# Moving the shared-expert scale preparation and the gate-logit drain from the batch after the last into the last attention batch

A Trainium2 kernel in raw Bass, reviewed for correctness before it was run.

## The reference

~~~python
import numpy as np
import jax
import jax.numpy as jnp
def _softmax(x, axis=-1):
    return jax.nn.softmax(x, axis=axis)
def _gelu(x):
    return jax.nn.gelu(x, approximate=True)
def _silu(x):
    return jax.nn.silu(x)
def _sigmoid(x):
    return jax.nn.sigmoid(x)
def _layernorm(x, axis=-1, eps=1e-05):
    m = jnp.mean(x, axis=axis, keepdims=True)
    v = jnp.var(x, axis=axis, keepdims=True)
    return (x - m) / jnp.sqrt(v + eps)
def _scatter_add(tgt, idx, src, axis=0):
    return tgt.at[idx].add(src)
def _segment_sum(src, seg, n):
    return jax.ops.segment_sum(src, seg, n)
kernel_name = 'mk_seq_preln_d1_jaxref_r4_b359d8'
def setup_inputs(seed: int=0):
    np.random.seed(seed)
    _w = jnp.asarray
    def _L0_attn_setup():
        import jax, jax.numpy as jnp
        import numpy as np
        import math
        N_HEAD = 16
        ROPE_BASE = 10000.0
        def _rope_as_in_source(x):
            B, H, T, hd = x.shape
            theta = 1.0 / ROPE_BASE ** (jnp.arange(0, hd, 2, dtype=jnp.float32) / hd)
            ang = jnp.arange(H, dtype=jnp.float32)[:, None] * theta[None, :]
            cos = jnp.cos(ang)[None, :, None, :]
            sin = jnp.sin(ang)[None, :, None, :]
            xr = x.reshape(B, H, T, hd // 2, 2)
            out = jnp.stack([xr[..., 0] * cos - xr[..., 1] * sin, xr[..., 1] * cos + xr[..., 0] * sin], axis=-1)
            return out.reshape(B, H, T, hd)
        key = jax.random.key(seed)
        ks = jax.random.split(key, 5)
        B, T, C = (2, 512, 256)
        s = 0.02
        return {'x': jax.random.normal(ks[0], (B, T, C), dtype=jnp.float32), 'W_attn': jax.random.normal(ks[1], (C, 3 * C), dtype=jnp.float32) * s, 'b_attn': jnp.zeros((3 * C,), dtype=jnp.float32), 'W_proj': jax.random.normal(ks[2], (C, C), dtype=jnp.float32) * s, 'b_proj': jnp.zeros((C,), dtype=jnp.float32)}
    _L0_attn_in = _L0_attn_setup()
    def _L0_ffn_setup():
        import jax, jax.numpy as jnp
        import numpy as np
        EPS = 1e-05
        LN_EPS = 1e-05
        NUM_EXPERTS = 8
        TOP_K = 2
        HIDDEN = 256
        INTER = 512
        def _swiglu(x, wg, wu, wd):
            return jax.nn.silu(x @ wg) * (x @ wu) @ wd
        key = jax.random.key(seed)
        ks = jax.random.split(key, 10)
        B, S, H, I, E = (8, 1024, HIDDEN, INTER, NUM_EXPERTS)
        std_h = 1.0 / np.sqrt(H)
        std_i = 1.0 / np.sqrt(I)
        return {'x': jax.random.normal(ks[0], (B, S, H), dtype=jnp.float32), 'ln_scale': jnp.ones((H,), dtype=jnp.float32), 'ln_bias': jnp.zeros((H,), dtype=jnp.float32), 'gate_w': jax.random.normal(ks[1], (E, H), dtype=jnp.float32) * 0.01, 'Wg': jax.random.normal(ks[2], (E, H, I), dtype=jnp.float32) * std_h, 'Wu': jax.random.normal(ks[3], (E, H, I), dtype=jnp.float32) * std_h, 'Wd': jax.random.normal(ks[4], (E, I, H), dtype=jnp.float32) * std_i, 'sWg': jax.random.normal(ks[5], (H, I), dtype=jnp.float32) * std_h, 'sWu': jax.random.normal(ks[6], (H, I), dtype=jnp.float32) * std_h, 'sWd': jax.random.normal(ks[7], (I, H), dtype=jnp.float32) * std_i}
    _L0_ffn_in = _L0_ffn_setup()
    _d = {'L0_attn_x': _L0_attn_in['x'], 'L0_attn_W_attn': _L0_attn_in['W_attn'], 'L0_attn_b_attn': _L0_attn_in['b_attn'], 'L0_attn_W_proj': _L0_attn_in['W_proj'], 'L0_attn_b_proj': _L0_attn_in['b_proj'], 'L0_ffn_ln_scale': _L0_ffn_in['ln_scale'], 'L0_ffn_ln_bias': _L0_ffn_in['ln_bias'], 'L0_ffn_gate_w': _L0_ffn_in['gate_w'], 'L0_ffn_Wg': _L0_ffn_in['Wg'], 'L0_ffn_Wu': _L0_ffn_in['Wu'], 'L0_ffn_Wd': _L0_ffn_in['Wd'], 'L0_ffn_sWg': _L0_ffn_in['sWg'], 'L0_ffn_sWu': _L0_ffn_in['sWu'], 'L0_ffn_sWd': _L0_ffn_in['sWd']}
    _x0 = _d['L0_attn_x']
    _d['L0_attn_x'] = jax.random.normal(jax.random.fold_in(jax.random.key(seed), 1), (16, 512, 256), dtype=_x0.dtype)
    del _x0
    return _d
def reference(L0_attn_x, L0_attn_W_attn, L0_attn_b_attn, L0_attn_W_proj, L0_attn_b_proj, L0_ffn_ln_scale, L0_ffn_ln_bias, L0_ffn_gate_w, L0_ffn_Wg, L0_ffn_Wu, L0_ffn_Wd, L0_ffn_sWg, L0_ffn_sWu, L0_ffn_sWd):
    def _L0_attn_ref(x, W_attn, b_attn, W_proj, b_proj):
        import jax, jax.numpy as jnp
        import numpy as np
        import math
        N_HEAD = 16
        ROPE_BASE = 10000.0
        def _rope_as_in_source(x):
            B, H, T, hd = x.shape
            theta = 1.0 / ROPE_BASE ** (jnp.arange(0, hd, 2, dtype=jnp.float32) / hd)
            ang = jnp.arange(H, dtype=jnp.float32)[:, None] * theta[None, :]
            cos = jnp.cos(ang)[None, :, None, :]
            sin = jnp.sin(ang)[None, :, None, :]
            xr = x.reshape(B, H, T, hd // 2, 2)
            out = jnp.stack([xr[..., 0] * cos - xr[..., 1] * sin, xr[..., 1] * cos + xr[..., 0] * sin], axis=-1)
            return out.reshape(B, H, T, hd)
        B, T, C = x.shape
        H = N_HEAD
        hd = C // H
        qkv = x @ W_attn + b_attn
        q, k, v = jnp.split(qkv, 3, axis=2)
        q = q.reshape(B, T, H, hd).transpose(0, 2, 1, 3)
        k = k.reshape(B, T, H, hd).transpose(0, 2, 1, 3)
        v = v.reshape(B, T, H, hd).transpose(0, 2, 1, 3)
        q = _rope_as_in_source(q)
        k = _rope_as_in_source(k)
        att = jnp.einsum('bhqd,bhkd->bhqk', q, k) * (1.0 / math.sqrt(hd))
        causal = jnp.tril(jnp.ones((T, T), dtype=bool))
        att = jnp.where(causal[None, None, :, :], att, -jnp.inf)
        att = jax.nn.softmax(att, axis=-1)
        y = jnp.einsum('bhqk,bhkd->bhqd', att, v)
        y = y.transpose(0, 2, 1, 3).reshape(B, T, C)
        return y @ W_proj + b_proj
    def _L0_ffn_ref(x, ln_scale, ln_bias, gate_w, Wg, Wu, Wd, sWg, sWu, sWd):
        import jax, jax.numpy as jnp
        import numpy as np
        EPS = 1e-05
        LN_EPS = 1e-05
        NUM_EXPERTS = 8
        TOP_K = 2
        HIDDEN = 256
        INTER = 512
        def _swiglu(x, wg, wu, wd):
            return jax.nn.silu(x @ wg) * (x @ wu) @ wd
        B, S, H = x.shape
        xf = x.reshape(-1, H)
        mu = jnp.mean(xf, axis=-1, keepdims=True)
        var = jnp.var(xf, axis=-1, keepdims=True)
        xn = (xf - mu) * jax.lax.rsqrt(var + LN_EPS) * ln_scale + ln_bias
        logits = xn @ gate_w.T
        probs = jax.nn.softmax(logits, axis=-1)
        tk_probs, tk_idx = jax.lax.top_k(probs, TOP_K)
        tk_probs = tk_probs / (jnp.sum(tk_probs, axis=-1, keepdims=True) + EPS)
        onehot = tk_idx[..., None] == jnp.arange(NUM_EXPERTS)[None, None, :]
        w = jnp.sum(tk_probs[..., None] * onehot.astype(tk_probs.dtype), axis=1)
        out = _swiglu(xf, sWg, sWu, sWd)
        for e in range(NUM_EXPERTS):
            out = out + w[:, e:e + 1] * _swiglu(xf, Wg[e], Wu[e], Wd[e])
        return out.reshape(B, S, H)
    x = L0_attn_x
    x = x + _L0_attn_ref(_layernorm(x, axis=-1), L0_attn_W_attn, L0_attn_b_attn, L0_attn_W_proj, L0_attn_b_proj)
    x = x + _L0_ffn_ref(_layernorm(x, axis=-1), L0_ffn_ln_scale, L0_ffn_ln_bias, L0_ffn_gate_w, L0_ffn_Wg, L0_ffn_Wu, L0_ffn_Wd, L0_ffn_sWg, L0_ffn_sWu, L0_ffn_sWd)
    return x
_drawn_inputs = setup_inputs
def setup_inputs(seed=0):
    import zlib
    import numpy as np
    out = dict(_drawn_inputs(seed))
    spreads = {'L0_attn_b_attn': (0.0, 0.1),
     'L0_attn_b_proj': (0.0, 0.1),
     'L0_ffn_ln_scale': (1.0, 0.2),
     'L0_ffn_ln_bias': (0.0, 0.1)}
    factors = {}
    for name, (base, spread) in spreads.items():
        noise = np.random.default_rng([zlib.crc32(name.encode()), seed]).standard_normal(out[name].shape)
        drawn = base * np.exp(spread * noise) if base else spread * noise
        out[name] = jnp.asarray(drawn.astype(out[name].dtype))
    for name, factor in factors.items():
        out[name] = (out[name] * factor).astype(out[name].dtype)
    return out
~~~

## The kernel before

This version passed the check below.

Parts that the change does not touch are left out, as marked.

~~~python
from contextlib import ExitStack
import numpy as np
import concourse.bass as bass
from concourse import mybir
F32 = mybir.dt.float32
F32R = mybir.dt.float32r
F16 = mybir.dt.float16
BF16 = mybir.dt.bfloat16
I32 = mybir.dt.int32
ALU = mybir.AluOpType
ACT = mybir.ActivationFunctionType
AX_X = mybir.AxisListType.X
RMAX = bass.bass_isa.ReduceOp.max
P = 128
EPS = 1e-5
X_SCALE = 2048.0
SHIFT_UNIT = 32768.0
MASKED = -1e30
ROWS_AHEAD = 4
GATHERED = 8
class Count:
    def __init__(self, sem):
# ... lines 23 to 29 left out
def build(nc, x, w_attn, b_attn, w_proj, b_proj, ln_scale, ln_bias, gate_w, Wg, Wu, Wd, sWg, sWu, sWd, rope, out):
    NTOK, C = x.shape
    T = 512
    NB = NTOK // T
    NT = T // P
    H = 16
    HD = C // H
    GH = 4
    NG = H // GH
    UN = 5
    LOADS = 12 * 16
    MROWS = 2 * 16
    KR = 48
    E = Wg.shape[0]
    HID = Wg.shape[2]
    TILES = NTOK // P
    BLOCKS = (2 * NTOK + E * (P - 1)) // P
    DBL = NTOK // P
    SINGLE = BLOCKS - 2 * DBL
    UNITS = DBL + SINGLE
    APART = DBL // (SINGLE + 1)
    assert SINGLE == E - 1 and DBL == APART * (SINGLE + 1)
    CC, HC = C // P, HID // P
    WG, WU, WD = 0, 2 * CC * HID, 4 * CC * HID
    SLOT = 4 * CC * HID + 2 * HC * C
    def scratch(name, shape, dt):
        return nc.dram_tensor(name, shape, dt, kind="Internal").ap()
# ... lines 57 to 63 left out
    with ExitStack() as ctx:
        def sb(name, shape, dt):
            return ctx.enter_context(nc.sbuf_tensor(name, shape, dt))
        ctx_a = ctx.enter_context(ExitStack())
        def sb_a(name, shape, dt):
            return ctx_a.enter_context(nc.sbuf_tensor(name, shape, dt))
        def sem(name):
            return ctx.enter_context(nc.semaphore(name))
        pair_s = ctx.enter_context(nc.psum_tensor("pair_s", [P, 2, 512], F32))
        pair_t = ctx.enter_context(nc.psum_tensor("pair_t", [P, 2, 512], F32))
        bank = [pair_s[:, 0], pair_s[:, 1], pair_t[:, 0], pair_t[:, 1]]
        bank += [ctx.enter_context(nc.psum_tensor(f"bank{i}", [P, 512], F32)) for i in range(4, 8)]
# ... lines 76 to 200 left out
        blk_wait = sb("blk_wait", [1, 2 * DBL], I32)
        ps_x, ps_l = bank[3], bank[5]
        ps_x16 = ps_x[:].bitcast(F16)
        ps_r = bank[5]
        ps_gate, ps_up, ps_down = (bank[0], bank[2]), (bank[1], bank[7]), (bank[4], bank[6])
        names = ("k_filled const_in w_in x_in0 x_in1 res_in ops0 ops1 qks0 qks1 "
                 "pool_const attn_w qk_topped biascols scales_done "
                 "xn_done shift_done xnT_in xh_done xl_done qk_in qkf_done qkh_done qkl_done v_in v_done "
                 "s_in max_done m_in m_done mrow_in t_in exp_done sel_done pv_in o_done "
                 "ot_in y_done yT_in yT_done pr_in x1_done xb_done "
                 "var_done rstd_done varb_done rstdb_done xf_done hi_done lo_done "
# ... lines 212 to 219 left out
        S = {n: sem(n) for n in names}
# ... lines 221 to 225 left out
        XN_BANK, QK_BANK, V_BANK = (ps_q, ps_y), (ps_s[0], ps_s[1], ps_o, ps_q), ps_t
        LOADS_AT, FIRST_AT, SCALE_AT, SECOND_AT = 2, 8, 17, 18
        EXP_AT, TOTALS_AT, RANKS_AT, SCATTERS_AT = 4, 4, 5, 15
        LAG, MAXIMA, M_ROWS, M_SP, O_OUT = 8, 0, 1, 2, 3
        MIX = (0, 2, 2, 3)
        XN_T, XN_HIGH, XN_LOW = ((0, 1), (0, 2)), ((0, 1), (0, 2)), ((0, 1), (0, 3))
        QK, QK_ROWS = ((0, 4), (1, 4), (2, 4), (3, 1)), ((1, 0), (2, 0), (3, 0), (3, 4))
        QK_HIGH, QK_LOW = ((1, 1), (2, 1), (3, 1), (0, 0)), ((1, 2), (2, 2), (3, 3), (0, 1))
        V_PROJ, V_PROJ_B, VALUES = ((1, 2), (2, 1)), ((1, 3), (2, 1)), ((1, 3), (2, 3))
        QK_STORE, QK_LOAD = ((2, 3), (0, 2)), ((2, 3), (0, 3))
        STATS, VARIANCE, RSTD, SHIFT = ((1, 0), (1, 2)), (1, 4), (1, 4), (2, 1)
        NORMALISE = ((2, 2), (2, 3), (2, 3), (3, 3))
        O_T = ((1, 4), (2, 2), (3, 2), (0, 1))
        DIVIDE = ((2, 1), (2, 2), (3, 2), (0, 2))
        Y_T, Y_OUT = ((2, 3), (0, 3)), ((3, 1), (0, 4))
        PROJ, PROJ_B = ((3, 3), (1, 1)), ((3, 4), (1, 1))
        X_BIAS = ((1, 4), (2, 0), (2, 3), (2, 4))
        X1, X1_STATS, X1_VARIANCE = ((3, 4), (1, 1)), ((0, 0), (1, 2)), ((0, 4), (2, 4))
        RSTD_B, ROWS = ((0, 4), (3, 0)), ((1, 3), (3, 1))
        HIGH, LOW = ((1, 4), (3, 1)), ((2, 0), (3, 3))
        XRES, ROWS_OUT = (1, 2), ((2, 2), (3, 4))
        PREP_MAX, PREP_TOP, PREP_SPREAD, PREP_SCALE, PREP_SUM, PREP_TAKE = (0, 4), (1, 0), (1, 1), (1, 1), (1, 2), (1, 3)
        PREP_HIGH, PREP_LOW = ((1, 2), (1, 3), (1, 4)), ((1, 3), (1, 4), (2, 0))
        def head_lag(table, j):
            return 0 if table[j] >= O_T[0] else 1
        def half_lag(j, *tables):
            lag, before = head_lag(PROJ_B, j), PROJ_B[j]
            for table in tables:
                lag += table[j] < before
                before = table[j]
            assert lag < 2
            return lag
        STEPS = (X1, X1_STATS, X1_VARIANCE, RSTD_B, ROWS, HIGH, LOW, ROWS_OUT)
        def heads_here(at, table, b, prev, prev2):
            return [(j, b - 1 - head_lag(table, j)) for j in range(len(table))
                    if table[j] == at and (prev2 if head_lag(table, j) else prev)]
        def halves_here(at, table, b, prev, prev2):
            before = STEPS[:[table is t for t in STEPS].index(True) + 1]
            return [(j, b - 1 - half_lag(j, *before)) for j in range(2)
                    if table[j] == at and (prev2 if half_lag(j, *before) else prev)]
        def batches(engine, body):
            full = dict(cur=True, prev=True, prev2=True, nxt=True, nxt2=True)
            body(0, 0, **{**full, "prev": False, "prev2": False})
            body(1, 1, **{**full, "prev2": False})
            body(2, 0, **full)
            for b in range(3, NB - 3):
                body(b, b % 2, **full)
            body(NB - 3, 1, **full)
            body(NB - 2, 0, **{**full, "nxt2": False})
            body(NB - 1, 1, **{**full, "nxt2": False, "nxt": False})
            body(NB, 0, cur=False, prev=True, prev2=True, nxt=False, nxt2=False)
            body(NB + 1, 1, cur=False, prev=False, prev2=True, nxt=False, nxt2=False)
        xtr_loaded = [S[f"xtr_in{k}"] for k in range(2)]
        xts_loaded = [S[f"xts_in{k}"] for k in range(4)]
        row_gathered = [S[f"rowg{k}"] for k in range(GATHERED)]
        y_added = [S[f"added{k}"] for k in range(ROWS_AHEAD + 1)]
        y_stored = [S[f"y_st{k}"] for k in range(ROWS_AHEAD)]
        x1_loaded = [S[f"x1t_in{k}"] for k in range(ROWS_AHEAD)]
        scattered = [S[f"scattered{k}"] for k in range(3)]
        xtl_loaded = [S[f"lrow_in{k}"] for k in range(7)]
        N_SH = TILES
        SH_UNITS = TILES // 2
        DRAIN = [(NB, g, s) for g in range(NG) for s in range(UN)][9:] + [
            (NB + 1, g, s) for g in range(NG) for s in range(UN)]
        PAIRS = 2 * (NB - 1)
        assert len(DRAIN) > PAIRS
        def drain_slot(b, g, s):
            return DRAIN.index((b, g, s)) if (b, g, s) in DRAIN else PAIRS + 1
        def columns_of(q):
            return (0, 16) if q == 0 else (6, 16) if q == NB - 1 else (1 + (q - 1) % 5, 16 * ((q - 1) // 5) + 16)
        def expert_parts(n, begin, step):
            return [(m // 3, m % 3) for m in range(step * (n - begin), step * (n - begin) + step) if 0 <= m < 3 * E]
        ORDER = []
        for n in range(DBL):
            d = (n - 1) % DBL
            ORDER.append((d, 2 * d, 2))
            if n % APART == APART - 1 and n < DBL - 1:
                ORDER.append((DBL + n // APART, 2 * DBL + n // APART, 1))
        assert len(ORDER) == UNITS
        BLOCK_AT = [first + t for _, first, n in ORDER for t in range(n)]
        UNIT_AT = [(q, t) for q, (_, _, n) in enumerate(ORDER) for t in range(n)]
# ... lines 307 to 317 left out
        def power_scale(dve, link, r):
            link.link(dve, nc.vector.tensor_scalar(top[:, r], top[:, r], 1e-9, None, ALU.max))
            link.link(dve, nc.vector.tensor_scalar(top[:, r].bitcast(I32), top[:, r].bitcast(I32), 0x7F800000,
                                                   None, ALU.bitwise_and))
            link.link(dve, nc.vector.reciprocal(inv[:, r], top[:, r]))
            link.link(dve, nc.vector.tensor_scalar(wsc[:, r], inv[:, r], 2.0 ** 14, None, ALU.mult))
        def scale_columns(dve, link, r):
            power_scale(dve, link, r)
            nc.vector.tensor_scalar(silu_s[:, r:r + 1], top[:, r, 0:1], 2.0 ** -25, None, ALU.mult)
            nc.vector.tensor_scalar(h_s[:, r:r + 1], inv[:, r, 0:1], 2.0 ** -28, None, ALU.mult)
            link.link(dve, nc.vector.scalar_tensor_tensor(out=y_s[:, r:r + 1], in0=top[:, r, 0:1],
                                                          scalar=2.0 ** -11, in1=top[:, r, 1:2],
                                                          op0=ALU.mult, op1=ALU.mult))
            link.link(dve, nc.vector.tensor_tensor(y_s[:, r:r + 1], y_s[:, r:r + 1], top[:, r, 2:3], ALU.mult))
            nc.vector.tensor_copy(wsc[:, r, 3:4], wsc[:, r, 0:1]).then_inc(S["wlo_done" if r == 0 else "top_in"], 1)
        MATS = ((WG, CC * HID), (WU, CC * HID), (WD, HC * C))
        block = ctx.enter_context(nc.Block())
        @block.sync
        def _(sp):
# ... lines 337 to 393 left out
            def body(b, par, cur, prev, prev2, nxt, nxt2):
# ... lines 395 to 398 left out
                for g in range(NG):
                    G = 4 * b + g
                    has1 = (cur or g < 1) and (prev or g >= 1)
                    for s in range(UN):
                        if s == M_SP and has1:
                            load_shift(G - 1, par if g >= 1 else 1 - par, (g - 1) % 4)
                        for j in range(2):
                            late = QK_LOW[2 * j + 1] < QK[2 * j + 1]
                            n, there = (b, cur and prev) if late else (b + 1, nxt)
                            npar = par if late else 1 - par
                            if there and (g, s) == QK_STORE[j]:
                                store_qk(n, npar, j)
                            piece = UN * g + s - (UN * QK_LOAD[j][0] + QK_LOAD[j][1])
                            if there and 0 <= piece < 6:
                                load_qk(n, npar, j, piece // 2, piece % 2)
                        if prev and (g, s) == XRES:
                            if some(2 * (b - 1)):
                                sp.wait_ge(S["x1_done"], 2 * (b - 1))
                                sp.sem_inc(S["sp_passed"], 1)
                            sp.dma_start(xres[:], xv[b - 1]).then_inc(S["res_in"], 16)
                        for j, bp in halves_here((g, s), ROWS_OUT, b, prev, prev2):
                            store_half(bp, j)
                        if cur and not nxt and s == M_SP + 1:
                            logit_columns(g)
                        if not cur:
                            if prev and (g, s) == (0, M_SP + 1):
                                for q in range(NG, 6):
                                    logit_columns(q)
                            k = drain_slot(b, g, s)
                            if k % 2 == 1 and 6 <= (k + 7) // 2 < NB - 1:
                                logit_columns((k + 7) // 2)
            def logit_columns(q):
                if q == 0:
                    sp.wait_ge(S["xn_done"], NB)
                    sp.wait_ge(S["stats_taken"], NB)
                elif q == 2:
                    sp.wait_ge(S["xnT_in"], 2 * NB)
                elif q in (3, 4):
                    for j in range(2):
                        sp.wait_ge(qk_stored[j], 32 * NB)
                elif q == 5:
                    sp.wait_ge(S["qkl_done"], 4 * NB)
                elif q > 5:
                    sp.wait_ge(S["lg_in"], 2 * (q - 5) + 2)
# ... lines 443 to 446 left out
            batches(sp, body)
            sp.wait_ge(S["lo_done"], 2 * NB)
            for stored in (*x1_stored, *xhl_stored):
                sp.wait_ge(stored, 16 * NB)
            sp.wait_ge(S["lg_in"], PAIRS)
            def columns(u):
                if u >= 6:
# ... lines 454 to 498 left out
        def _(pool):
# ... lines 500 to 540 left out
            def qk_high(n, i):
                pool.wait_ge(S["qkf_done"], 4 * n + i + 1)
                if some(32 * n):
                    pool.wait_ge(qk_stored[i // 2], 32 * n)
# ... lines 545 to 568 left out
            def body(b, par, cur, prev, prev2, nxt, nxt2):
                for g in range(NG):
                    G = 4 * b + g
# ... lines 572 to 599 left out
            batches(pool, body)
            pool.wait_ge(S["lo_done"], 2 * NB)
            for stored in (*x1_stored, *xhl_stored):
                pool.wait_ge(stored, 16 * NB)
            pool.wait_ge(S["lg_in"], PAIRS)
            nc.gpsimd.memset(rhalf[:], -0.5)
            nc.gpsimd.memset(zero_h[:], 0.0)
# ... lines 607 to 624 left out
            nc.gpsimd.iota(iota_u[:, 0:DBL], [[1, DBL]], base=0, channel_multiplier=0,
                           allow_small_or_imprecise_dtypes=True).then_inc(S["bconst"], 1)
            pool.wait_ge(S["bconst"], 2)
            pool.wait_ge(S["route_var"], 1)
# ... lines 629 to 694 left out
        def _(act):
# ... lines 696 to 709 left out
            def qk_rows(n, i, src=ps_q):
# ... lines 711 to 713 left out
                nc.scalar.activation(qkf[:, i % 2, :], src[:], ACT.Identity,
                                     bias=bcol[:, i:i + 1]).then_inc(S["qkf_done"], 1)
            def first_high(i):
                act.wait_ge(S["qk_in"], i + 1)
                nc.scalar.activation(qkh[:, i, :], QK_BANK[i][:], ACT.Identity,
                                     bias=bcol[:, i:i + 1]).then_inc(S["qkf_done"], 1)
            def prologue():
                for t in range(NT):
# ... lines 722 to 753 left out
            def body(b, par, cur, prev, prev2, nxt, nxt2):
                for g in range(NG):
                    G = 4 * b + g
                    has1 = (cur or g < 1) and (prev or g >= 1)
                    has2 = (cur or g < 2) and (prev or g >= 2)
                    for s in range(UN):
# ... lines 760 to 775 left out
                        if nxt2:
                            for t in range(NT):
                                if (g, s) == NORMALISE[t]:
                                    normalise(b + 2, par, t)
                        if nxt:
                            for c in range(2):
                                if (g, s) == XN_HIGH[c]:
                                    xn_high(b + 1, c)
                            for i in range(4):
                                if (g, s) == QK_ROWS[i] and QK_ROWS[i] >= QK[i]:
                                    qk_rows(b + 1, i)
                        for j, bp in heads_here((g, s), Y_OUT, b, prev, prev2):
                            k = 2 * bp + j
                            act.wait_ge(S["yT_in"], k + 1)
                            if some(k):
                                act.wait_ge(S["pr_in"], k)
                            nc.scalar.copy(y_t[:].rearrange("p t c n -> p (t c n)"),
                                           ps_y[:]).then_inc(S["yT_done"], 1)
                        for j, bp in halves_here((g, s), HIGH, b, prev, prev2):
                            residual_high(bp, j)
                        if not cur and prev and (g, s) in PREP_HIGH:
                            m = PREP_HIGH.index((g, s))
                            off, n = MATS[m]
                            act.wait_ge(S["top_in"], 1)
                            nc.scalar.activation(wsh[:, off:off + n], shared_raw[:, off // 2:off // 2 + n], ACT.Copy,
                                                 scale=wsc[:, 1, m:m + 1]).then_inc(S["shsplit_done"], 1)
            batches(act, body)
            def load_matrices(n):
                if n == 0:
                    act.wait_ge(S["lg_in"], TILES // 2)
                    act.wait_ge(S["u_in"], 4)
                    act.wait_ge(S["lo_done"], 2 * NB)
                    for stored in (*x1_stored, *xhl_stored):
                        act.wait_ge(stored, 16 * NB)
                else:
                    act.wait_ge(S["w_exp"], 32 * n)
# ... lines 812 to 870 left out
        def _(dve):
# ... lines 872 to 897 left out
            def first_low(i):
                dve.wait_ge(S["qkf_done"], i + 1)
                nc.vector.scalar_tensor_tensor(out=qkl[:, i, :], in0=QK_BANK[i][:], scalar=bcol[:, i:i + 1],
                                               in1=qkh[:, i, :], op0=ALU.add,
                                               op1=ALU.subtract).then_inc(S["qkl_done"], 1)
            def values(n, par, j, src=ps_q):
# ... lines 904 to 906 left out
                for t in range(2):
                    last = nc.vector.tensor_tensor(
                        v_op[:, par, 2 * j + t, :, 0:HD],
                        src[:, 256 * t:256 * t + 256].rearrange("p (h d) -> p h d", d=HD),
                        bvb[:].rearrange("p (h d) -> p h d", d=HD), ALU.add)
                last.then_inc(S["v_done"], 1)
            def prologue():
                nc.vector.memset(k_op[:], -SHIFT_UNIT).then_inc(S["k_filled"], 1)
# ... lines 915 to 972 left out
            def row_max(G, g, u):
# ... lines 974 to 984 left out
                else:
                    last = nc.vector.tensor_reduce(dst[:, :, :, 1],
                                                   pair_s[:].rearrange("p a (c n) -> p a c n", c=2), AX_X, ALU.max)
                last.then_inc(S["max_done"], 1)
            def divide(bp, q):
                k = 4 * bp + q
# ... lines 991 to 1036 left out
            def prepare_maxima():
                dve.wait_ge(S["shw_in"], 48)
                dve.wait_ge(S["misc_in"], 48)
                link.link(dve, nc.vector.memset(top[:], 0.0))
                nc.vector.tensor_reduce(top[:, 1, 0:3], shared_raw.rearrange("p (m n) -> p m n", m=3), AX_X,
                                        ALU.max, apply_absolute_value=True)
                for k in range(2):
                    for c in range(CC):
                        last = nc.vector.tensor_scalar(gs_t[:, CC * k + c], gate_t[:, c], lns[:, k, c:c + 1], None,
                                                       ALU.mult)
                link.link(dve, last)
                nc.vector.tensor_reduce(top[:, 2, 0:1], gs_t[:, 0:CC], mybir.AxisListType.XY, ALU.max,
                                        apply_absolute_value=True).then_inc(S["gprep"], 1)
            def peaks(n, turn, place):
                dve.wait_ge(S["peak_in"], turn)
                link.link(dve, nc.vector.tensor_reduce(peak[0:n, 0:1], place[0:n, 0:P], AX_X, ALU.max))
                nc.vector.tensor_scalar(peak[0:n, 1:1 + n], ident[0:n, 0:n], peak[0:n, 0:1], None, ALU.mult
                                        ).then_inc(S["peak_out"], 1)
            def prepare_scales():
                dve.wait_ge(S["topped"], 1)
                link.link(dve, nc.vector.tensor_copy(top[:, 1:3].rearrange("p r k -> p (r k)"), bank[1][:, P:P + 8]))
                scale_columns(dve, link, 1)
                power_scale(dve, link, 2)
                nc.vector.tensor_scalar(lg_s[:], top[:, 2, 0:1], 2.0 ** -25, None, ALU.mult)
                link.link(dve, nc.vector.tensor_scalar(gate_hl[:, 0], gs_t[:, 0:CC], wsc[:, 2, 0:1], None,
                                                       ALU.mult))
                nc.vector.scalar_tensor_tensor(out=gate_hl[:, 1], in0=gs_t[:, 0:CC], scalar=wsc[:, 2, 0:1],
                                               in1=gate_hl[:, 0], op0=ALU.mult, op1=ALU.subtract
                                               ).then_inc(S["top_in"], 1)
            def prepare_sums():
                dve.wait_ge(S["gsum"], 1)
                nc.vector.tensor_copy(sgb[:], bank[0][:, 0:2 * E].rearrange("p (k e) -> p k e", k=2)
                                      ).then_inc(S["sums_taken"], 1)
                dve.wait_ge(S["sums_taken"], 1)
            def prepare_low(m):
                off, n = MATS[m]
                dve.wait_ge(S["shsplit_done"], m + 1)
                nc.vector.scalar_tensor_tensor(out=wsh[:, off + n:off + 2 * n],
                                               in0=shared_raw[:, off // 2:off // 2 + n],
                                               scalar=wsc[:, 1, m:m + 1], in1=wsh[:, off:off + n],
                                               op0=ALU.mult, op1=ALU.subtract).then_inc(S["gprep"], 1)
            def body(b, par, cur, prev, prev2, nxt, nxt2):
                for g in range(NG):
                    G = 4 * b + g
                    for s in range(UN):
                        if cur:
                            row_max(G, g, s)
                        if nxt:
                            for c in range(2):
                                if (g, s) == XN_LOW[c]:
# ... lines 1087 to 1098 left out
                        for q, bp in heads_here((g, s), DIVIDE, b, prev, prev2):
                            divide(bp, q)
                        for j, bp in halves_here((g, s), X1, b, prev, prev2):
                            residual(bp, j)
                        for j, bp in halves_here((g, s), X1_STATS, b, prev, prev2):
                            residual_stats(bp, j)
                        for j, bp in halves_here((g, s), X1_VARIANCE, b, prev, prev2):
                            residual_variance(bp, j)
                        for j, bp in halves_here((g, s), ROWS, b, prev, prev2):
                            rows(bp, j)
                        for j, bp in halves_here((g, s), LOW, b, prev, prev2):
                            low(bp, j)
                        if not cur and prev and (g, s) == PREP_MAX:
                            prepare_maxima()
                        if not cur and prev and (g, s) == PREP_TOP:
                            peaks(8, 1, bank[1])
                        if not cur and prev and (g, s) == PREP_SCALE:
                            prepare_scales()
                        if not cur and prev and (g, s) == PREP_TAKE:
                            prepare_sums()
                        if not cur and prev and (g, s) in PREP_LOW:
                            prepare_low(PREP_LOW.index((g, s)))
            batches(dve, body)
            V = nc.vector
            ranks = ps_r[:].rearrange("p (t e) -> p t e", e=E)
            inclt = incl[:].rearrange("p e t -> p t e")
            def per_tile(v):
                return v.unsqueeze(2).broadcast_to([P, TILES, E])
            def per_expert(v):
                return v.unsqueeze(1).broadcast_to([P, TILES, E])
            def step(instruction):
                link.link(dve, instruction)
            def route_logits():
                dve.wait_ge(S["route_rstd"], 1)
                dve.wait_ge(S["lg_in"], TILES // 2)
                pl = ps_l[:].rearrange("p (t e) -> p t e", e=E)
                step(V.scalar_tensor_tensor(out=lg[:], in0=pl, scalar=lg_s[:], in1=per_tile(rvar[:, 1]),
                                            op0=ALU.mult, op1=ALU.mult))
                step(V.tensor_tensor(lg[:], lg[:], per_expert(sgb[:, 1]), ALU.add))
            def largest(k, src):
                step(V.tensor_reduce(m12[:, k], src[:], AX_X, ALU.max))
# ... lines 1140 to 1238 left out
            def deviations():
                dve.wait_ge(S["lo_done"], 2 * NB)
                for stored in (*x1_stored, *xhl_stored):
                    dve.wait_ge(stored, 16 * NB)
                dve.wait_ge(S["lg_in"], PAIRS)
                dve.wait_ge(S["bconst"], 2)
                step(V.tensor_scalar(rvar[:, 0], var_all[:], EPS, None, ALU.add))
# ... lines 1246 to 1248 left out
            def first(e, k):
                dve.wait_ge(S["w_exp"], 32 * ((3 * e + k) // 2) + 32)
                off, n = MATS[k]
                nc.vector.tensor_reduce(tops[:, k, e:e + 1], wraw[:, e + 1, off // 2:off // 2 + n], AX_X, ALU.max,
                                        apply_absolute_value=True).then_inc(S["wmax_done"], 1)
            def all_first():
                dve.wait_ge(S["wmax_done"], 3 * E)
# ... lines 1256 to 1264 left out
            AFTER = {0: (deviations,), 1: (route_logits, lambda: largest(0, lg)), 2: (lambda: one_hot(0),),
                     3: (lambda: one_hot(1),), 4: (count,), 5: (count_blocks,), 6: (rows_in_order,), 7: (place,),
                     FIRST_AT + E - 1: (all_first,), FIRST_AT + E: (experts_of_units,)}
            BETWEEN = {3: (lambda: largest(1, lg2),), 4: (choose,), 5: (weigh,)}
# ... lines 1269 to 1326 left out
        def _(pe):
            def transpose_xn(n, c, out=None):
                pe.wait_ge(S["xn_done"], n + 1)
                if out is None:
# ... lines 1331 to 1333 left out
                    else:
                        pe.wait_ge(S["qkl_done" if n == 1 else "qkf_done"], 4 * n)
                for t in range(NT):
                    last = nc.tensor.transpose(out[:, P * t:P * (t + 1)], xn[:, t, P * c:P * (c + 1)], ident[:])
# ... lines 1338 to 1346 left out
            def project_qk(n, i, out=None):
                if out is not None or i == 0:
                    pe.wait_ge(S["xl_done"], 2 * n + 2)
                elif i < 3:
                    pe.wait_ge(S["v_done"], 2 * n + i)
                else:
                    pe.wait_ge(S["qkf_done"], 4 * n + i)
                col = 256 * (i % 2) + P * (i // 2)
                out = ps_q if out is None else out
                products(out[:], [((wah[:, c, col:col + P], wal[:, c, col:col + P]),
                                    (xh[:, c, :], xl[:, c, :])) for c in range(2)]).then_inc(S["qk_in"], 1)
            def project_v(n, j, t, out=None):
                if out is not None:
                    pe.wait_ge(S["xl_done"], 2 * n + 2)
                elif t == 0:
                    pe.wait_ge(S["qkf_done"], 4 * n + j + 1)
                out = ps_q if out is None else out
                tok = slice(P * (2 * j + t), P * (2 * j + t + 1))
# ... lines 1365 to 1388 left out
            def scores(b, par, G, g, u):
# ... lines 1390 to 1393 left out
                if some(UN * G + u):
                    pe.wait_ge(S["max_done"], UN * G + u)
                def mm(pair, q, lo, start):
                    for a in range(2):
# ... lines 1398 to 1419 left out
            def maxima(b, G, g):
                pe.wait_ge(S["max_done"], UN * G)
                if some(G - 1):
                    pe.wait_ge(S["m_done"], G - 1)
# ... lines 1424 to 1450 left out
            def mix(G, gg, vpar, nb, piece):
                if piece == 0:
                    if some(G):
                        pe.wait_ge(S["o_done"], G)
                    pe.wait_ge(S["v_done"], 2 * (nb + 1))
                k = (0, 1, 3, 2)[piece]
                pe.wait_ge(S["sel_done"], UN * G + (2, 4, 4, 5)[piece])
# ... lines 1458 to 1486 left out
            def project_out(b, g, bp, j, t, tail):
                if t == 0:
                    pe.wait_ge(S["yT_done"], 2 * bp + j + 1)
                    pe.wait_ge(S["m_done"], 4 * NB if tail else 4 * b + g)
                    if tail:
                        pe.wait_ge(S["x1_done"], 2 * bp + j)
                for c in range(2):
                    last = nc.tensor.matmul(ps_m[:, 256 * t:256 * t + 256], y_t[:, t, c, :], wp[:, c, :],
                                            start=(c == 0), stop=(c == 1))
                if t == 1:
                    last.then_inc(S["pr_in"], 1)
            def body(b, par, cur, prev, prev2, nxt, nxt2):
                for g in range(NG):
                    G = 4 * b + g
                    has1 = (cur or g < 1) and (prev or g >= 1)
                    has2 = (cur or g < 2) and (prev or g >= 2)
                    for s in range(UN):
# ... lines 1504 to 1511 left out
                        for piece in range(NT):
                            if has2 and s == MIX[piece]:
                                mix(G - 2, (g - 2) % 4, par if g >= 2 else 1 - par, b if g >= 2 else b - 1, piece)
                        if nxt:
                            for c in range(2):
                                if (g, s) == XN_T[c]:
# ... lines 1518 to 1521 left out
                                if i < 2 and (g, s) == V_PROJ[i]:
                                    project_v(b + 1, i, 0)
                                if i < 2 and (g, s) == V_PROJ_B[i]:
                                    project_v(b + 1, i, 1)
                        for q, bp in heads_here((g, s), O_T, b, prev, prev2):
                            transpose_o(bp, (1 - par) if O_T[q] >= O_T[0] else par, q)
                        for j, bp in heads_here((g, s), Y_T, b, prev, prev2):
                            transpose_y(bp, j)
                        for j, bp in heads_here((g, s), PROJ, b, prev, prev2):
                            project_out(b, g, bp, j, 0, not cur)
                        for j, bp in heads_here((g, s), PROJ_B, b, prev, prev2):
                            project_out(b, g, bp, j, 1, not cur)
                        if not cur and prev and (g, s) == PREP_TOP:
                            pe.wait_ge(S["gprep"], 1)
                            pe.wait_ge(S["max_done"], UN * 4 * NB)
                            nc.tensor.transpose(bank[1][0:8, 0:P], top[:, 1:3].rearrange("p r k -> p (r k)"), ident[:]
                                                ).then_inc(S["peak_in"], 1)
                        if not cur and prev and (g, s) == PREP_SPREAD:
                            pe.wait_ge(S["peak_out"], 1)
                            nc.tensor.matmul(bank[1][:, P:P + 8], ones_f[0:8, :], peak[0:8, 1:9], start=True, stop=True
                                             ).then_inc(S["topped"], 1)
                        if not cur and prev and (g, s) == PREP_SUM:
                            pe.wait_ge(S["top_in"], 2)
                            for k in range(2):
                                for c in range(CC):
                                    last = nc.tensor.matmul(bank[0][:, E * k:E * (k + 1)], ones_f[:],
                                                            gs_t[:, CC * k + c], start=(c == 0), stop=(c == CC - 1))
                            last.then_inc(S["gsum"], 1)
                        if not cur and prev and (g, s) == DRAIN[0][1:]:
                            pe.wait_ge(S["sums_taken"], 1)
                        k = drain_slot(b, g, s)
                        if k < PAIRS:
                            at, arrived = columns_of(k // 2)
                            logits(k, xtl[at], xtl_loaded[at], arrived)
            def logits(k, columns, loaded, arrived):
                pe.wait_ge(loaded, arrived)
                if k == 0:
                    pe.wait_ge(S["top_in"], 2)
                    pe.wait_ge(S["qkl_done"], 4 * NB)
                    pe.wait_ge(S["v_done"], 2 * NB)
                for t in range(2):
                    at = slice(P * (2 * (k % 2) + t), P * (2 * (k % 2) + t + 1))
                    last = products(ps_l[:, (2 * k + t) * E:(2 * k + t + 1) * E],
                                    [((columns[:, c, at], columns[:, CC + c, at]),
                                      (gate_hl[:, 0, c, :], gate_hl[:, 1, c, :])) for c in range(CC)])
# ... lines 1567 to 1576 left out
            def hidden_half(out, rows, hh, w, begin, off):
                for k in range(2):
                    col = P * (2 * hh + k)
                    i = 0
                    for c in range(CC):
                        high, low = (off + part * CC * HID + c * HID + col for part in range(2))
                        for a, x in ((high, c), (high, CC + c), (low, c)):
                            stationary = wsh[:, a:a + P] if begin is None else wbuf[:, bass.ds(begin + a, P)]
                            last = nc.tensor.matmul(out[:, w * k:w * k + w], stationary, rows[:, x, 0:w],
                                                    start=(i == 0), stop=(i == 3 * CC - 1))
                            i += 1
# ... lines 1588 to 1617 left out
            for u in range(SH_UNITS):
# ... lines 1619 to 1634 left out
                if u == SCALE_AT - 1:
                    pe.wait_ge(S["wmax_done"], 3 * E + 1)
                    nc.tensor.transpose(ps_r[0:3, 0:P], run3[:], ident[:]).then_inc(S["peak_in"], 1)
                if u == SCALE_AT:
                    pe.wait_ge(S["peak_out"], 2)
# ... lines 1640 to 1658 left out
INPUTS = ["L0_attn_x", "L0_attn_W_attn", "L0_attn_b_attn", "L0_attn_W_proj", "L0_attn_b_proj",
          "L0_ffn_ln_scale", "L0_ffn_ln_bias", "L0_ffn_gate_w", "L0_ffn_Wg", "L0_ffn_Wu", "L0_ffn_Wd",
          "L0_ffn_sWg", "L0_ffn_sWu", "L0_ffn_sWd"]
def kernel(**inputs):
# ... lines 1663 to 1673 left out
    args = [nc.dram_tensor(n, a.shape, mybir.dt.from_np(a.dtype), kind="ExternalInput").ap()
            for n, a in arrays.items()]
    rows = arrays["in_L0_attn_x"].shape[0]
    out = nc.dram_tensor("out_x", (rows + P, shape[-1]), F32, kind="ExternalOutput").ap()
# ... lines 1678 to 1681 left out
~~~

## The change

In the last attention batch no next batch is being projected, so the bank that served those projections is idle. The change moves the preparation of the shared-expert and gate scales into that batch and runs its small transposes and matmuls in `ps_l` instead of the score banks. The gate-logit products now start at slot (2, 1) of batch NB-1, 18 slots earlier than before. The loads of their token columns on the sync queue, from q = 1 on, move forward with them.

~~~diff
--- before.py
+++ after.py
@@ -243,10 +243,10 @@
         X1, X1_STATS, X1_VARIANCE = ((3, 4), (1, 1)), ((0, 0), (1, 2)), ((0, 4), (2, 4))
         RSTD_B, ROWS = ((0, 4), (3, 0)), ((1, 3), (3, 1))
         HIGH, LOW = ((1, 4), (3, 1)), ((2, 0), (3, 3))
         XRES, ROWS_OUT = (1, 2), ((2, 2), (3, 4))
-        PREP_MAX, PREP_TOP, PREP_SPREAD, PREP_SCALE, PREP_SUM, PREP_TAKE = (0, 4), (1, 0), (1, 1), (1, 1), (1, 2), (1, 3)
-        PREP_HIGH, PREP_LOW = ((1, 2), (1, 3), (1, 4)), ((1, 3), (1, 4), (2, 0))
+        PREP_MAX, PREP_TOP, PREP_SPREAD, PREP_SCALE, PREP_SUM, PREP_TAKE = (0, 4), (1, 1), (1, 2), (1, 2), (1, 4), (1, 4)
+        PREP_HIGH, PREP_LOW = ((2, 0), (2, 3), (3, 2)), ((2, 1), (2, 4), (3, 4))
         def head_lag(table, j):
             return 0 if table[j] >= O_T[0] else 1
         def half_lag(j, *tables):
             lag, before = head_lag(PROJ_B, j), PROJ_B[j]
@@ -284,11 +284,11 @@
         scattered = [S[f"scattered{k}"] for k in range(3)]
         xtl_loaded = [S[f"lrow_in{k}"] for k in range(7)]
         N_SH = TILES
         SH_UNITS = TILES // 2
-        DRAIN = [(NB, g, s) for g in range(NG) for s in range(UN)][9:] + [
-            (NB + 1, g, s) for g in range(NG) for s in range(UN)]
+        DRAIN = [(b, g, s) for b in (NB - 1, NB, NB + 1) for g in range(NG) for s in range(UN)][11:]
         PAIRS = 2 * (NB - 1)
+        COLUMNS = ((0, 4), (1, 0), (1, 3), (1, 4), (2, 1), (2, 3))
         assert len(DRAIN) > PAIRS
         def drain_slot(b, g, s):
             return DRAIN.index((b, g, s)) if (b, g, s) in DRAIN else PAIRS + 1
         def columns_of(q):
@@ -417,17 +417,13 @@
                                 sp.sem_inc(S["sp_passed"], 1)
                             sp.dma_start(xres[:], xv[b - 1]).then_inc(S["res_in"], 16)
                         for j, bp in halves_here((g, s), ROWS_OUT, b, prev, prev2):
                             store_half(bp, j)
-                        if cur and not nxt and s == M_SP + 1:
-                            logit_columns(g)
-                        if not cur:
-                            if prev and (g, s) == (0, M_SP + 1):
-                                for q in range(NG, 6):
-                                    logit_columns(q)
-                            k = drain_slot(b, g, s)
-                            if k % 2 == 1 and 6 <= (k + 7) // 2 < NB - 1:
-                                logit_columns((k + 7) // 2)
+                        if cur and not nxt and (g, s) in COLUMNS:
+                            logit_columns(COLUMNS.index((g, s)))
+                        k = drain_slot(b, g, s)
+                        if k < PAIRS and k % 2 == 1 and 6 <= (k + 7) // 2 < NB - 1:
+                            logit_columns((k + 7) // 2)
             def logit_columns(q):
                 if q == 0:
                     sp.wait_ge(S["xn_done"], NB)
                     sp.wait_ge(S["stats_taken"], NB)
@@ -792,9 +788,9 @@
                             nc.scalar.copy(y_t[:].rearrange("p t c n -> p (t c n)"),
                                            ps_y[:]).then_inc(S["yT_done"], 1)
                         for j, bp in halves_here((g, s), HIGH, b, prev, prev2):
                             residual_high(bp, j)
-                        if not cur and prev and (g, s) in PREP_HIGH:
+                        if cur and not nxt and (g, s) in PREP_HIGH:
                             m = PREP_HIGH.index((g, s))
                             off, n = MATS[m]
                             act.wait_ge(S["top_in"], 1)
                             nc.scalar.activation(wsh[:, off:off + n], shared_raw[:, off // 2:off // 2 + n], ACT.Copy,
@@ -1053,9 +1049,9 @@
                 nc.vector.tensor_scalar(peak[0:n, 1:1 + n], ident[0:n, 0:n], peak[0:n, 0:1], None, ALU.mult
                                         ).then_inc(S["peak_out"], 1)
             def prepare_scales():
                 dve.wait_ge(S["topped"], 1)
-                link.link(dve, nc.vector.tensor_copy(top[:, 1:3].rearrange("p r k -> p (r k)"), bank[1][:, P:P + 8]))
+                link.link(dve, nc.vector.tensor_copy(top[:, 1:3].rearrange("p r k -> p (r k)"), ps_l[:, P:P + 8]))
                 scale_columns(dve, link, 1)
                 power_scale(dve, link, 2)
                 nc.vector.tensor_scalar(lg_s[:], top[:, 2, 0:1], 2.0 ** -25, None, ALU.mult)
                 link.link(dve, nc.vector.tensor_scalar(gate_hl[:, 0], gs_t[:, 0:CC], wsc[:, 2, 0:1], None,
@@ -1064,9 +1060,9 @@
                                                in1=gate_hl[:, 0], op0=ALU.mult, op1=ALU.subtract
                                                ).then_inc(S["top_in"], 1)
             def prepare_sums():
                 dve.wait_ge(S["gsum"], 1)
-                nc.vector.tensor_copy(sgb[:], bank[0][:, 0:2 * E].rearrange("p (k e) -> p k e", k=2)
+                nc.vector.tensor_copy(sgb[:], ps_l[:, 2 * P:2 * P + 2 * E].rearrange("p (k e) -> p k e", k=2)
                                       ).then_inc(S["sums_taken"], 1)
                 dve.wait_ge(S["sums_taken"], 1)
             def prepare_low(m):
                 off, n = MATS[m]
@@ -1107,17 +1103,17 @@
                         for j, bp in halves_here((g, s), ROWS, b, prev, prev2):
                             rows(bp, j)
                         for j, bp in halves_here((g, s), LOW, b, prev, prev2):
                             low(bp, j)
-                        if not cur and prev and (g, s) == PREP_MAX:
+                        if cur and not nxt and (g, s) == PREP_MAX:
                             prepare_maxima()
-                        if not cur and prev and (g, s) == PREP_TOP:
-                            peaks(8, 1, bank[1])
-                        if not cur and prev and (g, s) == PREP_SCALE:
+                        if cur and not nxt and (g, s) == PREP_TOP:
+                            peaks(8, 1, ps_l)
+                        if cur and not nxt and (g, s) == PREP_SCALE:
                             prepare_scales()
-                        if not cur and prev and (g, s) == PREP_TAKE:
+                        if cur and not nxt and (g, s) == PREP_TAKE:
                             prepare_sums()
-                        if not cur and prev and (g, s) in PREP_LOW:
+                        if cur and not nxt and (g, s) in PREP_LOW:
                             prepare_low(PREP_LOW.index((g, s)))
             batches(dve, body)
             V = nc.vector
             ranks = ps_r[:].rearrange("p (t e) -> p t e", e=E)
@@ -1530,25 +1526,26 @@
                         for j, bp in heads_here((g, s), PROJ, b, prev, prev2):
                             project_out(b, g, bp, j, 0, not cur)
                         for j, bp in heads_here((g, s), PROJ_B, b, prev, prev2):
                             project_out(b, g, bp, j, 1, not cur)
-                        if not cur and prev and (g, s) == PREP_TOP:
+                        if cur and not nxt and (g, s) == PREP_TOP:
                             pe.wait_ge(S["gprep"], 1)
-                            pe.wait_ge(S["max_done"], UN * 4 * NB)
-                            nc.tensor.transpose(bank[1][0:8, 0:P], top[:, 1:3].rearrange("p r k -> p (r k)"), ident[:]
+                            pe.wait_ge(S["qkf_done"], 4 * NB)
+                            pe.wait_ge(S["v_done"], 2 * NB)
+                            nc.tensor.transpose(ps_l[0:8, 0:P], top[:, 1:3].rearrange("p r k -> p (r k)"), ident[:]
                                                 ).then_inc(S["peak_in"], 1)
-                        if not cur and prev and (g, s) == PREP_SPREAD:
+                        if cur and not nxt and (g, s) == PREP_SPREAD:
                             pe.wait_ge(S["peak_out"], 1)
-                            nc.tensor.matmul(bank[1][:, P:P + 8], ones_f[0:8, :], peak[0:8, 1:9], start=True, stop=True
+                            nc.tensor.matmul(ps_l[:, P:P + 8], ones_f[0:8, :], peak[0:8, 1:9], start=True, stop=True
                                              ).then_inc(S["topped"], 1)
-                        if not cur and prev and (g, s) == PREP_SUM:
+                        if cur and not nxt and (g, s) == PREP_SUM:
                             pe.wait_ge(S["top_in"], 2)
                             for k in range(2):
                                 for c in range(CC):
-                                    last = nc.tensor.matmul(bank[0][:, E * k:E * (k + 1)], ones_f[:],
+                                    last = nc.tensor.matmul(ps_l[:, 2 * P + E * k:2 * P + E * (k + 1)], ones_f[:],
                                                             gs_t[:, CC * k + c], start=(c == 0), stop=(c == CC - 1))
                             last.then_inc(S["gsum"], 1)
-                        if not cur and prev and (g, s) == DRAIN[0][1:]:
+                        if (b, g, s) == DRAIN[0]:
                             pe.wait_ge(S["sums_taken"], 1)
                         k = drain_slot(b, g, s)
                         if k < PAIRS:
                             at, arrived = columns_of(k // 2)
~~~

## The check

The check is the build for the chip, then a run in the instruction-level simulator with its race detector on. The run must end, and the outputs must be finite and agree with the reference within bounds. The ways it can end:

A. it passes
B. a data race: two accesses to the same memory (SBUF, PSUM or DRAM) that nothing orders, a PSUM bank conflict among them
C. a semaphore race: a wait that different increments can meet, or an increment or clear that is not ordered with a wait and can change what the wait sees
D. deadlock or hang: instructions wait on each other for ever, whether the build finds the cycle, the simulator stops, or the run times out
E. NaN or inf turns up in an output or on the way
F. wrong values: finite, but they differ from the reference by more than the check allows
G. a read of memory that was never written or still holds another tile's data, or an access out of bounds
H. the build refuses the kernel: no space, an operand or instruction that the hardware rules do not allow, or a check of the builder such as low-precision accumulation
I. the chip stops the program with an error

## The review, before the run

**Constants.** NTOK = 8192 and T = 512, so NB = 16, PAIRS = 30, and each body has 20 slots. The new DRAIN drops 11 slots of body 15. Pair k therefore sits at slot 11+k: k=0 at (15,2,1), k=9 at (16,0,0), k=28 at (16,3,4), k=29 at (17,0,0). There are 49 slots, so the assert holds.

**`ps_l` (bank 5).** The definition of `ps_q` is left out. The waits on `qkl_done` and `v_done` before the first logit indicate that it is the same bank.
- Its last attention use is the projection of batch 15 in body 14. The readers are `qk_rows` (`qkf_done`) and `values` (`v_done`). PE now waits for `4 * NB` and `2 * NB`, which are the right totals.
- The old wait on `max_done` protected bank 1, which is no longer used here.
- Columns 0:128, 128:136 and 256:272 are disjoint.
- PE and DVE alternate through `peak_in`, `peak_out`, `topped`, `top_in`, `gsum` and `sums_taken`. No write meets a read of the bank.
- `start` clears bits and not data, as the Trainium skill says in "PSUM — Partial Sum Buffer". The two-matmul sums groups run one after the other.
- The first logit waits for `sums_taken`, so it cannot overwrite a value that has not been read.

**Order of the preparation.** `cur and not nxt` holds only for b = 15, so each step runs once.
- PE at (1,1) needs DVE (0,4), and DVE (1,1) needs PE (1,1).
- PE (1,2) needs DVE (1,1), and DVE (1,2) needs PE (1,2).
- PE (1,4) needs DVE (1,2), and `prepare_sums` needs PE (1,4).
- `row_max` precedes the preparation in each DVE slot, so scores are not held. No cycle appears.
- ACT's first high split at (2,0) follows `top_in`, and each low part waits for `shsplit_done`.

**Early columns.** q = 0..5 keep their explicit waits for the buffers they reuse. The last `store_qk` is issued at (15,0,2), before q = 3 waits for it at (1,4).

**Slot reuse.** q ≥ 6 is issued at pair k = 2q-7 and waits for `lg_in` of 2(q-5)+2. PE reaches that count two slots earlier, so this is safe.

**Source data of the columns.** This deserves the least trust. Columns of batch q need both halves of q in DRAM, because `arrived` grows by 16 for each q loaded into a column slot: one DMA brings all 512 tokens. The halves are written by `store_half` on the same sync engine, at `ROWS_OUT = ((2, 2), (3, 4))`.
- `half_lag` for j = 1 starts at 1, since PROJ_B[1] = (1,1) is before O_T[0]. It gains nothing afterwards, so bp = b-2. Half 0 also ends at lag 1.
- Batch 14 is therefore stored in body 16: half 0 at (2,2) and half 1 at (3,4).
- The condition `6 <= (k + 7) // 2 < NB - 1` admits q = 14 at k = 21. The new slot is 32, which is (16,2,2). The old slot was (17,2,0), after both stores.
- Batch 13 is safe: it is stored by (15,3,4) and loaded at (16,2,0).

So SP runs `store_half(14, 0)` and then `logit_columns(14)`, seven slots before it can issue `store_half(14, 1)`. The shared lines of `logit_columns` are left out. The old version passed the race detector, and its `lg_in` wait does not order the load after the store. A wait on the store semaphores must therefore be there, presumably 16·15 = 240 on each half.

Half 1's semaphore stands at 224, and its next increment comes from a later instruction of the same SP stream. SP stops for ever. PE then stops at k = 28, waiting for 48 on column slot 4, and the engines behind it follow. The Trainium skill's "Debugging Trainium Hangs" names unsatisfiable semaphore waits as a cause of hangs.

If no such wait existed, the load would read rows not yet stored, which would be a race or an unwritten read.

**Lesser doubts.** The allocations of `wsh` and `shared_raw`, and the issue point of `shw_in`, are not shown. Sharing memory with buffers live in body 15 would give a race. A load issued only in body 16 would be another deadlock. Numerics are unchanged.

Chances: A 5, B 5, C 1, D 85, E 0.5, F 1, G 2, H 0.5, I 0.
Forecast: D

## The result

The version deadlocked.

~~~text
DeadlockException: Deadlock detected!
simulate(): machine quiescent with 41 timeline(s) still parked — deadlock:
  core 0 I-1278: parked on SemWait { wait: SyncWait { sync_type: semaphore, id: 153, ant_name: Some("xhl_out1"), wait_mode: sem_ge_imm, wait_value: Some(240), wait_reg: None }, receive_overhead_ns: 0 }
  core 0 I-12811: parked on SemWait { wait: SyncWait { sync_type: semaphore, id: 136, ant_name: Some("ot_in"), wait_mode: sem_ge_imm, wait_value: Some(64), wait_reg: None }, receive_overhead_ns: 7 }
  core 0 I-12813: parked on DeviceAcquire { device: Engine { engine: DVE, component: WAIT_STAGE }, role: OTHER, parts: DeviceParts { mask: 65535, mode: 0 } }
  core 0 I-22456: parked on DeviceAcquire { device: Engine { engine: PE, component: WAIT_STAGE }, role: OTHER, parts: DeviceParts { mask: 65535, mode: 0 } }
  core 0 I-22456: parked on SemWait { wait: SyncWait { sync_type: semaphore, id: 223, ant_name: Some("lrow_in4"), wait_mode: sem_ge_imm, wait_value: Some(48), wait_reg: None }, receive_overhead_ns: 29 }
  core 0 I-22457: parked on DeviceAcquire { device: Engine { engine: PE, component: WAIT_STAGE }, role: OTHER, parts: DeviceParts { mask: 65535, mode: 0 } }
  core 0 I-22458: parked on DeviceAcquire { device: Engine { engine: PE, component: WAIT_STAGE }, role: OTHER, parts: DeviceParts { mask: 65535, mode: 0 } }
  core 0 I-22459: parked on DeviceAcquire { device: Engine { engine: PE, component: WAIT_STAGE }, role: OTHER, parts: DeviceParts { mask: 65535, mode: 0 } }
  core 0 I-22460: parked on DeviceAcquire { device: Engine { engine: PE, component: WAIT_STAGE }, role: OTHER, parts: DeviceParts { mask: 65535, mode: 0 } }
  core 0 I-22461: parked on DeviceAcquire { device: Engine { engine: PE, component: WAIT_STAGE }, role: OTHER, parts: DeviceParts { mask: 65535, mode: 0 } }
  core 0 I-22462: parked on DeviceAcquire { device: Engine { engine: PE, component: WAIT_STAGE }, role: OTHER, parts: DeviceParts { mask: 65535, mode: 0 } }
  core 0 I-22463: parked on DeviceAcquire { device: Engine { engine: PE, component: WAIT_STAGE }, role: OTHER, parts: DeviceParts { mask: 65535, mode: 0 } }
  core 0 I-22470: parked on DeviceAcquire { device: Engine { engine: PE, component: 
~~~

## The repair

A later version passed the same check. Against the failing version:

~~~diff
--- before.py
+++ after.py
@@ -279,19 +279,20 @@
         xts_loaded = [S[f"xts_in{k}"] for k in range(4)]
         row_gathered = [S[f"rowg{k}"] for k in range(GATHERED)]
         y_added = [S[f"added{k}"] for k in range(ROWS_AHEAD + 1)]
         y_stored = [S[f"y_st{k}"] for k in range(ROWS_AHEAD)]
         x1_loaded = [S[f"x1t_in{k}"] for k in range(ROWS_AHEAD)]
         scattered = [S[f"scattered{k}"] for k in range(3)]
         xtl_loaded = [S[f"lrow_in{k}"] for k in range(7)]
         N_SH = TILES
         SH_UNITS = TILES // 2
-        DRAIN = [(b, g, s) for b in (NB - 1, NB, NB + 1) for g in range(NG) for s in range(UN)][11:]
+        DRAIN = [(b, g, s) for b in (NB - 1, NB) for g in range(NG) for s in range(UN)][11:11 + 2 * (NB - 2)] + [
+            (NB + 1, g, s) for g in range(NG) for s in range(UN)][4:]
         PAIRS = 2 * (NB - 1)
         COLUMNS = ((0, 4), (1, 0), (1, 3), (1, 4), (2, 1), (2, 3))
         assert len(DRAIN) > PAIRS
         def drain_slot(b, g, s):
             return DRAIN.index((b, g, s)) if (b, g, s) in DRAIN else PAIRS + 1
         def columns_of(q):
             return (0, 16) if q == 0 else (6, 16) if q == NB - 1 else (1 + (q - 1) % 5, 16 * ((q - 1) // 5) + 16)
         def expert_parts(n, begin, step):
             return [(m // 3, m % 3) for m in range(step * (n - begin), step * (n - begin) + step) if 0 <= m < 3 * E]
@@ -415,20 +416,22 @@
                             if some(2 * (b - 1)):
                                 sp.wait_ge(S["x1_done"], 2 * (b - 1))
                                 sp.sem_inc(S["sp_passed"], 1)
                             sp.dma_start(xres[:], xv[b - 1]).then_inc(S["res_in"], 16)
                         for j, bp in halves_here((g, s), ROWS_OUT, b, prev, prev2):
                             store_half(bp, j)
                         if cur and not nxt and (g, s) in COLUMNS:
                             logit_columns(COLUMNS.index((g, s)))
                         k = drain_slot(b, g, s)
-                        if k < PAIRS and k % 2 == 1 and 6 <= (k + 7) // 2 < NB - 1:
+                        if k < PAIRS and k % 2 == 1 and 6 <= (k + 7) // 2 < NB - 2:
                             logit_columns((k + 7) // 2)
+                        if (b, g, s) == (NB + 1, 0, 0):
+                            logit_columns(NB - 2)
             def logit_columns(q):
                 if q == 0:
                     sp.wait_ge(S["xn_done"], NB)
                     sp.wait_ge(S["stats_taken"], NB)
                 elif q == 2:
                     sp.wait_ge(S["xnT_in"], 2 * NB)
                 elif q in (3, 4):
                     for j in range(2):
                         sp.wait_ge(qk_stored[j], 32 * NB)
~~~

## Which parts matter

Each of these was run through the same check:

- only the part of the repair at lines 288 to 288 (from `DRAIN = [(b, g, s) for b in (NB - 1, NB, NB + 1) for g in range(NG) fo`) of the failing version: deadlocked, as before
- only the part of the repair at lines 424 to 426 (from `if k < PAIRS and k % 2 == 1 and 6 <= (k + 7) // 2 < NB - 1:`) of the failing version: passed the check

## Why

**The change.** The new `DRAIN` drops 11 slots of batch NB-1. The sync-queue test becomes `if k < PAIRS and k % 2 == 1 and 6 <= (k + 7) // 2 < NB - 1:`. The loads of token columns from q = 6 on thus move to earlier slots along with the logits. For the last batch this test admits, its load now comes before the store of its second half.

**The arithmetic.** NB is 16 and a body has 20 slots, so pair k sits at slot 11+k counted from the start of body 15.
- `logit_columns(14)` is issued at k = 21, slot 32, which is body 16, (2,2).
- Batch 14 is written by `store_half` at `ROWS_OUT = ((2, 2), (3, 4))`.
- `half_lag` is 1 for both halves there, so bp = b-2. In body 16 half 0 of batch 14 goes out at (2,2) and half 1 at (3,4).
- In the version before, k = 21 fell at body 17, (2,0), after both stores.

**Waiter and holder.** Both are on the sync engine. In code order `logit_columns(14)` at (16,2,2) comes first, and `store_half(14, 1)` at (16,3,4) comes seven slots later. The tool shows a wait on `xhl_out1` for 240, which is 16·15, the fifteenth store of half 1. Batches 0 to 13 give 14·16 = 224. The missing 16 can come only from a store that the waiting stream has not reached. No other engine is needed to close the cycle.

**The other parked instructions.**
- `lrow_in4` at 48 is `columns_of(14)` = (4, 48). PE waits there at k = 28, body 16, (3,4), for the load that SP never issues.
- `ot_in` at 64 fits `divide` of the last quarter of batch 15. Its transpose, at `O_T[3]` = (0,1) of body 17, stands after PE's stuck logit.

**The repair.** The deciding part is on the sync queue. The bound becomes `< NB - 2`, which takes batch 14 out of the k = 21 slot. `if (b, g, s) == (NB + 1, 0, 0):` then issues `logit_columns(NB - 2)` one slot after `store_half(14, 1)`. This part alone passed. It is a cure: the wait stays and the store now precedes it.

With this part alone, PE still waits at (16,3,4) for a load issued at (17,0,0). The run shows that the store and the load do not depend on that point of PE.

The new `DRAIN` in the repair deadlocked alone, as before. It keeps pairs 0 to 27 where they were and moves pairs 28 and 29 to (17,0,4) and (17,1,0), so k = 21 on SP is unchanged. It is not needed for the check. It spares PE a stall before the load arrives, which no run shown measures.

The move of the scale preparation into `ps_l` is kept by the repaired version, so it is not the cause.

**Not settled.** The shared wait lines of `logit_columns` and the body of `store_half` are not printed. That I-1278 is on the sync engine, and that `xhl_out1` counts half 1, are inferred from the arithmetic and not stated by the message.

## On a chip

It would hang a chip too: the sync queue waits for an increment that only a later instruction of the same queue would start, so the run would end in a timeout. This rests on the code's order and on the Trainium skill's "Debugging Trainium Hangs", which names unsatisfiable semaphore waits as a cause of hangs; no chip run is shown.

## The review in hindsight

The forecast was right, and for the right cause. The deciding step was to put the load and the stores of one batch on the same slot scale: "So SP runs `store_half(14, 0)` and then `logit_columns(14)`, seven slots before it can issue `store_half(14, 1)`." This needed `half_lag` worked out for each half, and the last q that the condition admits, not only a typical one. Batch 13 was checked beside it and found safe, which fixed the fault on one batch.

The wait itself stands in lines left out. The review inferred it from the race-free earlier version and gave its value, "presumably 16·15 = 240 on each half", and the stuck PE wait, "48 on column slot 4". The tool printed both numbers. No real flaw shows.

## What to carry to other kernels

When a load is moved earlier in a hand-scheduled stream, compare its new slot with the slot of each store that produces its data, for the last trip the condition admits as well as a middle one. If load and store are issued by the same engine, a wait in that engine's stream that needs the store's own increment can never be met when it stands before the store, however correct its count is. Delaying only the consumer of the load does not help then: here the run with just the later PE slots still deadlocked, and the run that moved the load behind the store passed.
